# A change to a kernel

A Trainium2 kernel in raw Bass. Each change is traced through the code before it is run; then its result is given, and at the end why.

## The inputs

The reference program's inputs, by name, type and shape:

~~~text
x: float32 [32, 128, 128]
ctx_1024: float32 [32, 128, 128]
mask_BxS2_fk1: float32 [32, 128]
L0_xattn_Wq: float32 [128, 128]
L0_xattn_bq: float32 [128]
L0_xattn_Wk: float32 [128, 128]
L0_xattn_bk: float32 [128]
L0_xattn_Wv: float32 [128, 128]
L0_xattn_bv: float32 [128]
L0_xattn_Wo: float32 [128, 128]
L0_xattn_bo: float32 [128]
L0_ffn_gate_w: float32 [32, 128]
L0_ffn_w1: float32 [32, 128, 96]
L0_ffn_w3: float32 [32, 128, 96]
L0_ffn_w2: float32 [32, 96, 128]
L0_ffn_e_bias: float32 [32]
L1_xattn_Wq: float32 [128, 1024]
L1_xattn_Wk: float32 [128, 1024]
L1_xattn_Wv: float32 [128, 1024]
L1_xattn_Wo: float32 [1024, 128]
L1_ffn_gate_w: float32 [128, 8]
L1_ffn_w1: float32 [8, 128, 64]
L1_ffn_w3: float32 [8, 128, 64]
L1_ffn_w2: float32 [8, 64, 128]
L1_ffn_ws1: float32 [128, 128]
L1_ffn_ws3: float32 [128, 128]
L1_ffn_ws2: float32 [128, 128]
~~~

## The kernel

This version passes the check below. Parts that the changes do not touch are left out, as marked.

~~~python
import concourse.bass as bass
from concourse import mybir
from contextlib import ExitStack
import math
import numpy as np
F32 = mybir.dt.float32
F32R = mybir.dt.float32r
F16 = mybir.dt.float16
ACT = mybir.ActivationFunctionType
ALU = mybir.AluOpType
AX = mybir.AxisListType
B, S, D = 32, 128, 128
P = 128
H = 16
D0, D1 = D // H, 64
GB = 4
G = B // GB
# ... lines 18 to 54 left out
def attention(nc, mem, layer, bank, x_all, ctx_all, const, weights):
    c = Attn(layer)
    RW, HD = c.rows, c.hd
    NF = len(c.fills)
    T4 = GB * P
    def sb(name, shape, dt=F32):
        return mem.enter_context(nc.sbuf_tensor(f"{name}_l{layer}", shape, dt))
    def sem(name):
        return mem.enter_context(nc.semaphore(f"{name}_l{layer}"))
# ... lines 64 to 75 left out
    else:
        q_pad = sb("q_pad", [P, 2, c.nchunk, 4, T4], F16)
# ... lines 78 to 85 left out
    v_hi = sb("v_hi", [P, 2, GB, H, HD + 1], F16)
    v_lo = sb("v_lo", [P, 2, GB, H, HD + 1], F16)
    negmax = sb("negmax", [P, 2, P])
    negmax_t = sb("negmax_t", [P, 2, P], F16)
# ... lines 90 to 97 left out
    s_stats, s_mv, s_var, s_rstd, s_xhat, s_ctx = (sem(n) for n in ("stats", "mv", "var", "rstd", "xhat", "ctx"))
    s_fill, s_upper, s_lower = sem("fill"), sem("upper"), sem("lower")
    s_max_mm, s_max = sem("max_mm"), sem("max")
    s_nmt_mm, s_nmt = sem("nmt_mm"), sem("nmt")
    s_scores, s_exp, s_exp_hi, s_exp_lo = sem("scores"), sem("exp"), sem("exp_hi"), sem("exp_lo")
    s_pv, s_den, s_rden, s_att = sem("pv"), sem("den"), sem("rden"), sem("att")
    s_att_mm, s_att_t, s_out_mm, s_x = sem("att_mm"), sem("att_t"), sem("out_mm"), sem("x")
    s_set, s_vcol, s_qrow = sem("set"), sem("vcol"), sem("qrow")
    s_apart = sem("apart")
# ... lines 107 to 118 left out
    with nc.Block() as block:
        @block.tensor
        def _(pe):
            def fill(g, parity, i):
# ... lines 123 to 143 left out
                elif layer:
                    w_hi, w_lo = weights["wv"]
                    j, half = divmod(n, 2)
                    cols, tok = slice(half * 512, (half + 1) * 512), slice(j * P, (j + 1) * P)
# ... lines 148 to 150 left out
                else:
                    w_hi, w_lo = weights["wv"]
                    for j in range(GB):
                        oj, tok = o[:, j * D:(j + 1) * D], slice(j * P, (j + 1) * P)
# ... lines 155 to 159 left out
            def maxima(u, g, parity, t, wait):
# ... lines 161 to 165 left out
                tok = slice(j * P, (j + 1) * P)
                for i, (ch, row, _) in enumerate(c.unit(r)):
                    rows = slice(row, row + RW)
# ... lines 169 to 172 left out
            def transpose_maxima(b, j, wait):
# ... lines 174 to 176 left out
                nc.tensor.transpose(bank[TR_BANK][:, 0:P], negmax[:, j % 2, :], ident[:]).then_inc(s_nmt_mm, 1)
            def scores(u, b, parity, s, wait):
                j, r = divmod(s, NU)
                if r == 0:
                    pe.wait_ge(s_nmt, b + 1)
                if wait:
                    pe.wait_ge(s_exp_hi, u - 1)
                tok = slice(j * P, (j + 1) * P)
# ... lines 185 to 187 left out
                for i, (ch, row, _) in enumerate(c.unit(r)):
                    rows = slice(row, row + RW)
                    o = bank[T_BANK[r % 2]][:, i * P:(i + 1) * P]
                    if layer:
# ... lines 192 to 194 left out
                        nc.tensor.matmul(o, k_b[rows, parity, ch, tok], qa, start=False, stop=False)
                    sel = const["sel"][rows, (4 * r + i if layer == 0 else ch), :]
                    last_ = nc.tensor.matmul(o, sel, negmax_t[rows, j % 2, :], start=False, stop=layer == 1 or i == 3)
                last_.then_inc(s_scores, 1)
            def values(u, g, parity, s, wait):
                j, r = divmod(s, NU)
# ... lines 201 to 207 left out
                for i, (_, _, h) in enumerate(c.unit(r)):
                    o = bank[PV_BANK][:, i * (HD + 1):(i + 1) * (HD + 1)]
                    q = slice(i * P, (i + 1) * P)
                    nc.tensor.matmul(o, p_hi[:, r, q], v_hi[:, parity, j, h, :], start=True, stop=False)
                    nc.tensor.matmul(o, p_hi[:, r, q], v_lo[:, parity, j, h, :], start=False, stop=False)
                    last_ = nc.tensor.matmul(o, p_lo[:, r, q], v_hi[:, parity, j, h, :], start=False, stop=True)
                last_.then_inc(s_pv, 1)
# ... lines 215 to 222 left out
            def out(b):
                pe.wait_ge(s_att_t, b * c.natt + c.natt)
                n = H * HD // P
# ... lines 226 to 241 left out
            def body(g, parity, first, last):
                for s in range(US):
                    j, r = divmod(s, NU)
# ... lines 245 to 266 left out
            def tail():
                for n in range(LAG, 0, -1):
                    values(B * NU - n, G - 1, 1, US - n, wait=True)
# ... lines 270 to 274 left out
        def _(act):
            def fill(g, parity, i):
# ... lines 277 to 279 left out
                if kind in "xc":
                    nc.scalar.activation((x_hi if kind == "x" else c_hi)[:, :], o[:, :],
                                         ACT.Copy).then_inc(s_upper, 1)
                elif kind in "qk" and layer == 0:
                    m = "qk".index(kind)
                    nc.scalar.activation(rounded_qk[:, m, :], o[:, :], ACT.Identity,
                                         scale=const["low"][:, m:m + 1],
                                         bias=weights["low_bias"][:, 4 * m + n:4 * m + n + 1]).then_inc(s_upper, 1)
                elif kind in "qk":
                    nc.scalar.activation((q_a if kind == "q" else k_a)[:, parity, n, :], o[:, :],
                                         ACT.Copy).then_inc(s_upper, 1)
                elif layer:
                    j, half = divmod(n, 2)
                    nh = H // 2
                    nc.scalar.activation(v_hi[:, parity, j, half * nh:(half + 1) * nh, 0:HD],
                                         o[:, :].rearrange("p (h d) -> p h d", d=HD), ACT.Copy,
                                         scale=mask_g[:, parity, j:j + 1]).then_inc(s_upper, 1)
                else:
                    nc.scalar.activation(v_hi[:, parity, :, :, 0:HD].rearrange("p j h d -> p (j h) d"),
                                         o[:, :].rearrange("p (h d) -> p h d", d=HD), ACT.Copy).then_inc(s_upper, 1)
            def transposed_maxima(b, j):
                act.wait_ge(s_nmt_mm, b + 1)
                nc.scalar.activation(negmax_t[:, j % 2, :], bank[TR_BANK][:, 0:P], ACT.Copy).then_inc(s_nmt, 1)
            def exponentials(u, r, wait):
                act.wait_ge(s_scores, u + 1)
                if wait:
                    act.wait_ge(s_pv, u - NU + 1)
                nc.scalar.activation(probs[:, r, :], bank[T_BANK[r % 2]][:, :], ACT.Exp,
                                     scale=c.scale, bias=lift[:, :]).then_inc(s_exp, 1)
                nc.scalar.activation(p_hi[:, r, :], bank[T_BANK[r % 2]][:, :], ACT.Exp,
                                     scale=c.scale, bias=lift[:, :]).then_inc(s_exp_hi, 1)
            def transposed_att(b, n):
                act.wait_ge(s_att_mm, b * c.natt + n + 1)
                width = 512 if layer else P
                nc.scalar.activation(att_t[:, n * 512:n * 512 + width], bank[TR_BANK][:, 0:width],
                                     ACT.Copy).then_inc(s_att_t, 1)
# ... lines 316 to 322 left out
            def body(g, parity, first, last):
                for s in range(US):
                    j, r = divmod(s, NU)
# ... lines 326 to 345 left out
        def _(dve):
            def statistics(g):
                for j in range(GB):
                    last_ = nc.vector.bn_stats(stats[:, j, :], x_all[:, bass.ds((g * GB + j) * D, D)])
                last_.then_inc(s_stats, 1)
                dve.wait_ge(s_stats, g + 1)
                dve.sem_inc(s_apart, 1)
                for j in range(GB):
                    last_ = nc.vector.bn_aggr(meanvar[:, j, :], stats[:, j, :])
                last_.then_inc(s_mv, 1)
            def normalise(g):
                dve.wait_ge(s_rstd, g + 1)
                for j in range(GB):
                    last_ = nc.vector.tensor_scalar(xhat[:, j, :], x_all[:, bass.ds((g * GB + j) * D, D)],
                                                    meanvar[:, j, 0:1], rstd[:, j:j + 1],
                                                    ALU.subtract, ALU.mult)
                last_.then_inc(s_xhat, 1)
            def fill(g, parity, i):
# ... lines 364 to 366 left out
                if kind in "xc":
                    hi, lo = (x_hi, x_lo) if kind == "x" else (c_hi, c_lo)
                    last_ = nc.vector.tensor_tensor(lo[:, :], o[:, :], hi[:, :].bitcast(F32), ALU.subtract)
                elif kind in "qk" and layer == 0:
                    m = "qk".index(kind)
                    last_ = nc.vector.scalar_tensor_tensor(
                        q_row[:, :] if kind == "q" else k_a[:, parity, n, :], o[:, :],
                        weights["bias"][:, 4 * m + n:4 * m + n + 1], rounded_qk[:, m, :], ALU.add, ALU.subtract)
                    if kind == "q":
                        last_.then_inc(s_qrow, 1)
                        dve.wait_ge(s_qrow, g * c.nchunk + n + 1)
                        for part in range(4):
                            last_ = nc.vector.tensor_scalar(q_pad[:, parity, n, part, :], q_row[:, :],
                                                            const["quarter"][:, part:part + 1], None, ALU.mult)
                elif kind in "qk":
                    hi, lo = (q_a, q_b) if kind == "q" else (k_a, k_b)
                    last_ = nc.vector.tensor_tensor(lo[:, parity, n, :], o[:, :], hi[:, parity, n, :], ALU.subtract)
                elif layer:
                    j, half = divmod(n, 2)
                    heads = slice(half * (H // 2), (half + 1) * (H // 2))
                    last_ = nc.vector.scalar_tensor_tensor(
                        v_lo[:, parity, j, heads, 0:HD], o[:, :].rearrange("p (h d) -> p h d", d=HD),
                        mask_g[:, parity, j:j + 1], v_hi[:, parity, j, heads, 0:HD], ALU.mult, ALU.subtract)
                else:
                    last_ = nc.vector.tensor_tensor(
                        v_lo[:, parity, :, :, 0:HD].rearrange("p j h d -> p (j h) d"),
                        o[:, :].rearrange("p (h d) -> p h d", d=HD),
                        v_hi[:, parity, :, :, 0:HD].rearrange("p j h d -> p (j h) d"), ALU.subtract)
                last_.then_inc(s_lower, 1)
            def maxima(u, t):
                j, r = divmod(t, NU)
                dve.wait_ge(s_max_mm, u + 1)
                m0 = 4 * r if layer == 0 else c.unit(r)[0][1] + c.unit(r)[0][0]
                nc.vector.tensor_reduce(negmax[:, j % 2, m0:m0 + 4],
                                        bank[M_BANK[t % 2]][:, :].rearrange("p (a b) -> p a b", b=P),
                                        AX.X, ALU.max, negate=True).then_inc(s_max, 1)
            def attention_out(u, j, r):
                dve.wait_ge(s_pv, u + 1)
# ... lines 405 to 410 left out
                if layer == 0:
                    dst = att[:, j % 2, h0 * HD:(h0 + 4) * HD].rearrange("p (h d) -> p h d", d=HD)
                else:
                    dst = att[:, j % 2, :].rearrange("p (c n d) -> p c n d", n=c.npart, d=HD)
                    dst = dst[:, h0 // c.npart:h0 // c.npart + 4, h0 % c.npart, :]
                nc.vector.tensor_tensor(dst, o[:, :, 0:HD],
                                        rden[:, r % 2, :].unsqueeze(2).broadcast_to([P, 4, HD]),
# ... lines 418 to 422 left out
            def prologue():
                nc.vector.memset(negmax[:, :, :], 0.0)
                nc.vector.memset(v_lo[:, :, :, :, HD], 0.0)
                if layer == 0:
                    nc.vector.memset(v_hi[:, :, :, :, HD], 1.0)
                nc.vector.memset(lift[:, :], LN_LIFT).then_inc(s_set, 1)
                dve.wait_ge(s_set, 1)
                statistics(0)
# ... lines 431 to 435 left out
            def body(g, parity, first, last):
                for s in range(US):
                    j, r = divmod(s, NU)
                    b, u = g * GB + j, g * US + s
                    prev = not (first and j == 0)
                    if s == 0 and not last:
                        statistics(g + 1)
# ... lines 443 to 460 left out
        def _(pool):
            def deviation(g):
                pool.wait_ge(s_mv, g + 1)
                nc.gpsimd.tensor_tensor(vareps[:, :], meanvar[:, :, 1], const["eps"][:, :].broadcast_to([P, GB]),
                                        ALU.add).then_inc(s_var, 1)
                pool.wait_ge(s_var, (2 if layer else 1) * g + 1)
                nc.gpsimd.tensor_tensor((invdev if layer else rstd)[:, :], vareps[:, :],
                                        const["power"][:, :].broadcast_to([P, GB]),
# ... lines 469 to 474 left out
            def context(g, parity, wait, values=False):
# ... lines 476 to 483 left out
                nc.gpsimd.tensor_tensor(ctxm[:, :, :], step_tiles(ctx_all, g).rearrange("p (j d) -> p j d", d=D),
                                        columns.unsqueeze(2).broadcast_to([P, GB, D]),
                                        ALU.mult).then_inc(s_ctx, 1)
                if values:
                    pool.wait_ge(s_pv, US * (g - 1))
                    pool.sem_inc(s_apart, 1)
                nc.gpsimd.tensor_copy(mask_g[:, parity, :], columns)
                nc.gpsimd.tensor_copy(v_hi[:, parity, :, :, HD],
                                      columns.unsqueeze(2).broadcast_to([P, GB, H])).then_inc(s_vcol, 1)
            def lower_probs(u, r):
                pool.wait_ge(s_exp_hi, u + 1)
                nc.gpsimd.tensor_tensor(p_lo[:, r, :], probs[:, r, :], p_hi[:, r, :],
                                        ALU.subtract).then_inc(s_exp_lo, 1)
            def prologue():
                context(0, 0, wait=False)
                deviation(0)
            def body(g, parity, first, last):
                for s in range(US):
                    if s == 0 and not last:
                        deviation(g + 1)
                    lower_probs(g * US + s, s % NU)
# ... lines 505 to 523 stand in the diff
        return mem.enter_context(nc.sbuf_tensor(f"{name}_a0", shape, dt))
    def sem(name):
        return mem.enter_context(nc.semaphore(f"{name}_a0"))
    ident = const["ident"]
    xhat = sb("xhat", [P, GB, D])
    stats, meanvar = sb("stats", [P, GB, 6]), sb("meanvar", [P, GB, 2])
    vareps, rstd = sb("vareps", [P, GB]), sb("rstd", [P, GB])
# ... lines 531 to 548 stand in the diff
    s_rden, s_att, s_att_mm, s_att_t, s_out, s_x = (sem(n) for n in ("rden", "att", "att_mm", "att_t", "out", "x"))
# ... lines 550 to 597 stand in the diff
                    last_ = nc.tensor.matmul(T_BANK[:, 2 * (s % 2) + r % 2, :], k_x[:, par, r, tok], q_pad[:, par, r, :, tok],
                                             start=True, stop=True)
                last_.then_inc(s_sc, 1)
# ... lines 601 to 607 stand in the diff
                    pe.wait_ge(s_max, s)
                for r in (2 * j, 2 * j + 1):
                    for i in range(4):
                        last_ = nc.tensor.matmul(M_BANK[:, r % 2, i * P:(i + 1) * P], q_pad[:, par, r, i, tok],
                                                 k_x[:, par, r, tok], start=True, stop=True)
# ... lines 613 to 624 stand in the diff
                if j == 0 and b:
                    pe.wait_ge(s_x, b)
                for r in (2 * j, 2 * j + 1):
                    for i in range(4):
                        h = 4 * r + i
                        o = PV[:, h * (D0 + 1):(h + 1) * (D0 + 1)]
                        q = slice((4 * (r % 2) + i) * P, (4 * (r % 2) + i + 1) * P)
                        hi, lo = v_hi[:, par, b % GB, h, :], v_lo[:, par, b % GB, h, :]
# ... lines 633 to 635 left out
                last_.then_inc(s_pv, 1)
# ... lines 637 to 643 left out
            def fill(s):
                g, kind = fill_of(s)
                n = 5 * g + kind
                if n:
                    pe.wait_ge(s_lo, n)
                b = (s + LM0 - 2) // 2
                if 0 <= b < B:
                    pe.wait_ge(s_nmt, b + 1)
                if kind == 0:
                    pe.wait_ge(s_xhat, g + 1)
                if kind < 2:
                    for t in range(GB):
                        src = xhat[:, t, :] if kind == 0 else ctx_all[:, (g * GB + t) * D:(g * GB + t + 1) * D]
                        last_ = nc.tensor.transpose(F_BANK[:, t * P:(t + 1) * P], src, ident[:])
                elif kind < 4:
                    w_hi, w_lo = w["wq" if kind == 2 else "wk"]
                    m_hi, m_lo = (x_hi, x_lo) if kind == 2 else (c_hi, c_lo)
                    nc.tensor.matmul(F_BANK, w_hi[:, :], m_hi[:, :], start=True, stop=False)
                    nc.tensor.matmul(F_BANK, w_hi[:, :], m_lo[:, :], start=False, stop=False)
                    last_ = nc.tensor.matmul(F_BANK, w_lo[:, :], m_hi[:, :], start=False, stop=True)
                else:
                    w_hi, w_lo = w["wv"]
                    for t in range(GB):
                        o, tok = F_BANK[:, t * D:(t + 1) * D], slice(t * P, (t + 1) * P)
                        nc.tensor.matmul(o, c_hi[:, tok], w_hi[:, :], start=True, stop=False)
                        nc.tensor.matmul(o, c_hi[:, tok], w_lo[:, :], start=False, stop=False)
                        last_ = nc.tensor.matmul(o, c_lo[:, tok], w_hi[:, :], start=False, stop=True)
                last_.then_inc(s_fill, 1)
            for s in range(FIRST, LAST):
                even = s % 2 == 0
                if 0 <= s < NP:
                    scores(s)
                if not even and 0 <= s - 2 < NP:
                    values(s - 2)
                if even and 0 <= s + LM0 - 2 < NP:
                    transpose_maxima((s + LM0 - 2) // 2, s)
                if 0 <= s + LM0 < NP:
                    maxima(s + LM0)
                if even and 0 <= s - 4 < NP:
                    project((s - 4) // 2)
                if fill_of(s):
                    fill(s)
                if even and 0 <= s - 2 < NP:
                    values(s - 2)
                if not even and 0 <= s - 3 < NP:
                    transpose_att((s - 3) // 2)
        @block.scalar
        def _(act):
            def fill(s):
                g, kind = fill_of(s)
                n = 5 * g + kind
                act.wait_ge(s_fill, n + 1)
                if kind < 2:
# ... lines 697 to 710 stand in the diff
                even = s % 2 == 0
                if even and 0 <= s - 4 < NP:
                    b = (s - 4) // 2
                    act.wait_ge(s_att_mm, b + 1)
                    if b:
                        act.wait_ge(s_out, b)
                    nc.scalar.activation(att_t[:, :], ATT_T, ACT.Copy).then_inc(s_att_t, 1)
                if 0 <= s < NP:
                    act.wait_ge(s_sc, s + 1)
                    if s >= 2:
                        act.wait_ge(s_plo, s - 1)
                    if s >= RING0:
                        act.wait_ge(s_pv, s - RING0 + 1)
                    pair = T_BANK[:, 2 * (s % 2):2 * (s % 2) + 2, :].rearrange("p a n -> p (a n)")
                    nc.scalar.activation(probs[:, s % 2, :], pair, ACT.Exp, scale=scale)
                    nc.scalar.activation(p_hi[:, s % RING0, :], pair, ACT.Exp, scale=scale).then_inc(s_exp_hi, 1)
# ... lines 727 to 735 stand in the diff
        def _(dve):
            def statistics(g):
                for t in range(GB):
                    last_ = nc.vector.bn_stats(stats[:, t, :], x_all[:, (g * GB + t) * D:(g * GB + t + 1) * D])
                last_.then_inc(s_stats, 1)
                dve.wait_ge(s_stats, g + 1)
                if g:
                    dve.wait_ge(s_xhat, g)
                for t in range(GB):
                    last_ = nc.vector.bn_aggr(meanvar[:, t, :], stats[:, t, :])
                last_.then_inc(s_mv, 1)
            def lower(s):
                g, kind = fill_of(s)
                n = 5 * g + kind
                dve.wait_ge(s_hi, n + 1)
                if kind < 2:
                    hi, lo = (x_hi, x_lo) if kind == 0 else (c_hi, c_lo)
                    last_ = nc.vector.tensor_tensor(lo[:, :], F_BANK, hi[:, :].bitcast(F32), ALU.subtract)
                elif kind < 4:
                    m = kind - 2
                    t = (q_hl, k_hl)[m]
                    last_ = nc.vector.scalar_tensor_tensor(t[:, 1, :], F_BANK, w["bias"][:, m:m + 1], t[:, 0, :],
# ... lines 758 to 766 stand in the diff
                dve.wait_ge(s_mm, s + 1)
                if j == 0 and b >= 2:
                    dve.wait_ge(s_nmt_mm, b - 1)
                nc.vector.tensor_reduce(negmax[:, b % 2, 8 * j:8 * j + 8], M_BANK.rearrange("p r (i k) -> p (r i) k", k=P),
                                        AX.X, ALU.max, negate=True).then_inc(s_max, 1)
            def normalise(b):
                dve.wait_ge(s_pv, 2 * b + 2)
                o = PV[:, 0:H * (D0 + 1)].rearrange("p (h d) -> p h d", d=D0 + 1)
                nc.vector.reciprocal(rden[:, :], o[:, :, D0]).then_inc(s_rden, 1)
# ... lines 776 to 778 left out
                nc.vector.tensor_tensor(att[:, :].rearrange("p (h d) -> p h d", d=D0), o[:, :, 0:D0],
                                        rden[:, :].unsqueeze(2).broadcast_to([P, H, D0]),
# ... lines 781 to 785 left out
            nc.vector.memset(nothing[:, :], 0.0)
            nc.vector.memset(k_x[:, :, :, :], 1.0)
            nc.vector.memset(q_pad[:, 0, :, :, :], 0.0).then_inc(s_clear, 1)
            nc.vector.memset(v_lo[:, :, :, :, D0], 0.0)
            nc.vector.memset(v_hi[:, :, :, :, D0], 1.0).then_inc(s_set, 1)
            dve.wait_ge(s_set, 1)
            statistics(0)
            for s in range(FIRST, LAST):
                even = s % 2 == 0
                if not even and 0 <= s - 3 < NP:
                    normalise((s - 3) // 2)
                if 0 <= s + LM0 < NP:
                    maxima(s + LM0)
                if even and 0 <= s - 4 < NP:
# ... lines 800 to 807 stand in the diff
                pool.wait_ge(s_mv, g + 1)
                nc.gpsimd.tensor_tensor(vareps[:, :], meanvar[:, :, 1], const["eps"][:, :].broadcast_to([P, GB]),
                                        ALU.add).then_inc(s_var, 1)
                pool.wait_ge(s_var, g + 1)
                nc.gpsimd.tensor_tensor(rstd[:, :], vareps[:, :], const["power"][:, :].broadcast_to([P, GB]),
                                        ALU.pow).then_inc(s_rstd, 1)
                pool.wait_ge(s_rstd, g + 1)
                if g:
                    pool.wait_ge(s_fill, 5 * (g - 1) + 1)
                for t in range(GB):
                    last_ = nc.gpsimd.tensor_scalar(xhat[:, t, :], x_all[:, (g * GB + t) * D:(g * GB + t + 1) * D],
# ... lines 819 to 828 stand in the diff
                                            ALU.subtract).then_inc(s_plo, 1)
def load_and_split(nc, mem, pairs, plain):
    widest = max(hi.shape[1] for _, hi, _ in pairs)
    stage = [mem.enter_context(nc.sbuf_tensor(f"stage_{nc.next_id()}", [P, widest], F32)) for _ in range(2)]
    s_in = [mem.enter_context(nc.semaphore(f"staged_{nc.next_id()}")) for _ in pairs]
    s_plain = mem.enter_context(nc.semaphore(f"plain_{nc.next_id()}"))
    s_hi = mem.enter_context(nc.semaphore(f"split_upper_{nc.next_id()}"))
    s_lo = mem.enter_context(nc.semaphore(f"split_lower_{nc.next_id()}"))
    with nc.Block() as block:
        @block.sync
        def _(sp):
            for n, (src, hi, _) in enumerate(pairs):
                if n >= 2:
                    sp.wait_ge(s_lo, n - 1)
                sp.dma_start(shaped(stage[n % 2][:, 0:hi.shape[1]], src), src).then_inc(s_in[n], 16)
            for src, dst in plain:
                sp.dma_start(dst, src).then_inc(s_plain, 16)
            if plain:
                sp.wait_ge(s_plain, 16 * len(plain))
        @block.scalar
        def _(act):
            for n, (_, hi, _) in enumerate(pairs):
                act.wait_ge(s_in[n], 16)
                nc.scalar.activation(hi, stage[n % 2][:, 0:hi.shape[1]], ACT.Copy).then_inc(s_hi, 1)
        @block.vector
        def _(dve):
            for n, (_, hi, lo) in enumerate(pairs):
                dve.wait_ge(s_hi, n + 1)
                nc.vector.tensor_tensor(lo, stage[n % 2][:, 0:hi.shape[1]], hi.bitcast(F32),
                                        ALU.subtract).then_inc(s_lo, 1)
# ... lines 859 to 862 left out
def layer0_weights(nc, mem, bank, const, d, w, raw):
    s_raw, s_mm, s_hi, s_lo = (mem.enter_context(nc.semaphore(n)) for n in ("raw_in", "turned", "split_hi", "split_lo"))
    with nc.Block() as block:
        @block.sync
        def _(sp):
            for n in ("wq", "wk", "wv", "wo", "gate", "bv", "bo"):
                sp.dma_start(raw[n], d[n]).then_inc(s_raw, 16)
            sp.dma_start(w["bias"][:, 0:1], d["bq"]).then_inc(s_raw, 16)
            sp.dma_start(w["bias"][:, 1:2], d["bk"]).then_inc(s_raw, 16)
            sp.wait_ge(s_raw, 16 * 9)
        split = [("wq", P), ("wk", P), ("wv", P), ("gate", E0)]
        @block.tensor
        def _(pe):
            pe.wait_ge(s_raw, 16 * 9)
            for n, (name, rows) in enumerate(split + [("wo", P)]):
                nc.tensor.transpose(bank[n][:, 0:rows], raw[name], const["ident"][0:rows, 0:rows]).then_inc(s_mm, 1)
# ... lines 879 to 881 left out
        def _(act):
            for n, (name, width) in enumerate(split):
                act.wait_ge(s_mm, n + 1)
                nc.scalar.activation(w[name][0][:, :], bank[n][:, 0:width], ACT.Copy).then_inc(s_hi, 1)
            act.wait_ge(s_mm, 5)
            nc.scalar.activation(w["wo"][:, :], bank[4][:, 0:P], ACT.Copy).then_inc(s_hi, 1)
        @block.vector
        def _(dve):
            for n, (name, width) in enumerate(split):
                dve.wait_ge(s_hi, n + 1)
                nc.vector.tensor_tensor(w[name][1][:, :], bank[n][:, 0:width], w[name][0][:, :].bitcast(F32),
                                        ALU.subtract).then_inc(s_lo, 1)
            dve.wait_ge(s_mm, 6)
            nc.vector.tensor_tensor(w["bo"][0:1, :], bank[5][0:1, 0:D], raw["bo"], ALU.add)
def ffn(nc, mem, layer, bank, x_all, const, w, out):
# ... lines 897 to 901 left out
    def sb(name, shape, dt=F32):
        return mem.enter_context(nc.sbuf_tensor(f"{name}_f{layer}", shape, dt))
    def sem(name):
        return mem.enter_context(nc.semaphore(f"{name}_f{layer}"))
    def early(name, shape, dt=F32):
        return routing.enter_context(nc.sbuf_tensor(f"{name}_f{layer}", shape, dt))
# ... lines 908 to 924 left out
    s_stats, s_mv, s_var, s_rstd, s_xhat = (sem(n) for n in ("stats", "mv", "var", "rstd", "xhat"))
    s_tr, s_up, s_low, s_route = sem("tr"), sem("up"), sem("low"), sem("route")
# ... lines 927 to 931 left out
    with nc.Block() as block:
        @block.tensor
        def _(pe):
# ... lines 935 to 944 left out
            for g in range(G):
# ... lines 946 to 953 left out
            logits(G - 1, 0)
        @block.scalar
        def _(act):
            for g in range(G):
                act.wait_ge(s_tr, g + 1)
                nc.scalar.activation(x_hi[:, g * 512:(g + 1) * 512], bank[g % 2][:, :], ACT.Copy).then_inc(s_up, 1)
            act.wait_ge(s_route, G)
# ... lines 961 to 965 left out
        def _(dve):
# ... lines 967 to 974 left out
            def lower(g):
                dve.wait_ge(s_up, g + 1)
                nc.vector.tensor_tensor(x_lo[:, g * 512:(g + 1) * 512], bank[g % 2][:, :],
                                        x_hi[:, g * 512:(g + 1) * 512].bitcast(F32), ALU.subtract).then_inc(s_low, 1)
            norm(0)
            for g in range(G):
                if g + 1 < G:
# ... lines 982 to 985 left out
                for t in range(nt):
                    last_ = nc.vector.tensor_scalar(xhat[:, g % 2, t, :],
                                                    x_all[:, (g * nt + t) * D:(g * nt + t + 1) * D],
                                                    meanvar[:, g % 2, t, 0:1], rstd[:, g % 2, t:t + 1],
                                                    ALU.subtract, ALU.mult)
# ... lines 991 to 993 left out
            lower(G - 1)
        @block.gpsimd
        def _(pool):
            for g in range(G):
# ... lines 998 to 1001 left out
                nc.gpsimd.tensor_tensor(rstd[:, g % 2, :], vareps[:, g % 2, :],
                                        const["power"][:, :].broadcast_to([P, nt]), ALU.pow).then_inc(s_rstd, 1)
    s_c, s_ct, s_cu = sem("choice"), sem("comb_tr"), sem("comb_up")
    s_comb = sem("comb")
    with nc.Block() as block:
        @block.vector
        def _(dve):
# ... lines 1009 to 1017 left out
            if layer == 0:
                after(nc.vector.tensor_tensor(biased[:, :, 0:ne], score[:, :, :],
                                              w["ebias"][:, :].unsqueeze(1).broadcast_to([P, B, ne]), ALU.add))
# ... lines 1021 to 1034 left out
            for h in range(2):
                if layer:
                    nc.vector.memset(comb[:, :, h * half + ne:h * half + half], 1.0)
                last_ = nc.vector.tensor_tensor(comb[:, :, h * half:h * half + ne], score[:, :, :],
                                                total[:, :].unsqueeze(2).broadcast_to([P, B, ne]), ALU.mult)
            last_.then_inc(s_comb, 1)
            for g in range(G):
                dve.wait_ge(s_cu, g + 1)
                nc.vector.tensor_tensor(comb_t[0:2 * half, g * 512:(g + 1) * 512], bank[g % 2][0:2 * half, :],
                                        comb_up[:, g % 2, :].bitcast(F32), ALU.subtract).then_inc(s_ct, 1)
        @block.tensor
        def _(pe):
            pe.wait_ge(s_comb, 1)
            for g in range(G):
# ... lines 1049 to 1055 left out
        def _(act):
            for g in range(G):
                act.wait_ge(s_tr, G + g + 1)
                if g >= 2:
                    act.wait_ge(s_ct, g - 1)
                nc.scalar.activation(comb_up[:, g % 2, :], bank[g % 2][0:2 * half, :], ACT.Copy,
# ... lines 1062 to 1070 left out
    s_g, s_silu, s_u, s_cm, s_a, s_wh, s_wl, s_y, s_yt, s_ytr, s_x, s_hid = (
        sem(n) for n in ("gate_mm", "silu", "up_mm", "comb_mm", "weighed", "weighed_hi", "weighed_lo", "down", "y_t",
                         "y_tr", "x", "hid"))
    s_store = sem("store")
    GATE, UP, CB, YB, TB = [bank[0], bank[1]], [bank[2], bank[3]], [bank[4], bank[5]], bank[6], bank[7]
    def steps(loop, body):
        body(0, 0, True)
        body(1, 1, False)
        with loop(1, G // 2) as pair:
            body(2 * pair, 0, False)
            body(2 * pair + 1, 1, False)
    with nc.Block() as block:
        @block.tensor
        def _(pe):
            def up(g, k, parity, first):
# ... lines 1086 to 1090 left out
                for (hi, lo), dst, done in ((w["w1"], GATE[n], s_g), (w["w3"], UP[n], s_u)):
                    if done is s_u and not (first and k < 2):
                        pe.wait_ge(s_hid, g * nc_ + k - 1)
                    nc.tensor.matmul(dst[:, :], hi[:, a], x1, start=True, stop=False)
                    nc.tensor.matmul(dst[:, :], lo[:, a], x1, start=False, stop=False)
                    nc.tensor.matmul(dst[:, :], hi[:, a], x2, start=False, stop=True).then_inc(done, 1)
# ... lines 1097 to 1129 left out
            for k in range(nc_ - 2, nc_):
                down(G - 1, k, 1, False)
            back(G - 1, 1, False)
        @block.scalar
        def _(act):
            def upper(g, k, parity, first):
# ... lines 1136 to 1139 left out
                nc.scalar.activation(w_hi[:, slot, :], weighted[:, (parity * nc_ + k) % 2, :],
                                     ACT.Copy).then_inc(s_wh, 1)
            def result(g, parity, first):
# ... lines 1143 to 1145 left out
                nc.scalar.activation(y_t[:, parity, :], YB[:, :], ACT.Copy).then_inc(s_yt, 1)
# ... lines 1147 to 1160 left out
            upper(G - 1, nc_ - 1, 1, False)
            result(G - 1, 1, False)
        @block.vector
        def _(dve):
# ... lines 1165 to 1183 left out
            add(G - 1)
        @block.gpsimd
        def _(pool):
            def body(g, parity, first):
                for k in range(nc_):
                    n, slot = g * nc_ + k, (parity * nc_ + k) % ring
                    pool.wait_ge(s_wh, n + 1)
                    nc.gpsimd.tensor_tensor(w_lo[:, slot, :], weighted[:, (parity * nc_ + k) % 2, :],
                                            w_hi[:, slot, :].bitcast(F32), ALU.subtract).then_inc(s_wl, 1)
            steps(pool.Fori, body)
        if out is not None:
            @block.sync
            def _(sp):
                for g in range(G):
                    sp.wait_ge(s_x, g + 1)
                    sp.dma_start(out[:, g * GB:(g + 1) * GB, :],
                                 x_all[:, g * GB * D:(g + 1) * GB * D].rearrange("p (b d) -> p b d", d=D)).then_inc(s_store, 16)
                sp.wait_ge(s_store, 16 * G)
def program(nc, a, out, spill):
    with ExitStack() as mem:
        def sb(name, shape, dt=F32):
            return mem.enter_context(nc.sbuf_tensor(name, shape, dt))
        psum = mem.enter_context(nc.psum_tensor("psum", [P, 8, 512], F32))
        bank = [psum[:, i, :] for i in range(8)]
# ... lines 1208 to 1220 left out
        with nc.Block() as block:
            @block.sync
            def _(sp):
                for dst, src in ((const["ident"][:, :], a["c_ident"]), (maskt[:, :], a["mask_BxS2_fk1"]),
# ... lines 1225 to 1229 left out
                    sp.dma_start(dst, src).then_inc(s_in, 16)
# ... lines 1231 to 1244 left out
        with ExitStack() as scope:
            def sc(name, shape, dt=F32):
                return scope.enter_context(nc.sbuf_tensor(name, shape, dt))
            w = {n: (sc(f"{n}0_hi", [P, P], F32R), sc(f"{n}0_lo", [P, P], F32R)) for n in ("wq", "wk", "wv")}
            w |= {"wo": sc("wo0", [P, D]), "bias": sc("bias0", [P, 2]), "bo": bo0, "gate": gate0}
            raw = {n: sc(f"raw_{n}", [P, P])[:, :] for n in ("wq", "wk", "wv", "wo")}
            raw |= {"gate": sc("raw_gate", [E0, P])[:, :], "bv": sc("raw_bv", [P, 1])[:, :], "bo": sc("raw_bo", [1, D])[:, :]}
            layer0_weights(nc, scope, bank, const,
                           {"wq": a["L0_xattn_Wq"], "wk": a["L0_xattn_Wk"], "wv": a["L0_xattn_Wv"],
                            "wo": a["L0_xattn_Wo"], "gate": a["L0_ffn_gate_w"],
                            "bq": a["L0_xattn_bq"].unsqueeze(1), "bk": a["L0_xattn_bk"].unsqueeze(1),
                            "bv": a["L0_xattn_bv"].unsqueeze(1), "bo": a["L0_xattn_bo"].unsqueeze(0)}, w, raw)
            attention0(nc, scope, psum, x_all, ctx_all, const, w, spill)
        with ExitStack() as scope:
            def sc(name, shape, dt=F32):
                return scope.enter_context(nc.sbuf_tensor(name, shape, dt))
# ... lines 1261 to 1274 left out
        with ExitStack() as scope:
            def sc(name, shape, dt=F32):
                return scope.enter_context(nc.sbuf_tensor(name, shape, dt))
            w = {n: (sc(f"{n}1_hi", [P, H * D1], F32R), sc(f"{n}1_lo", [P, H * D1], F32R)) for n in ("wq", "wk", "wv")}
            w["wo"] = sc("wo1", [P, H * D1 // P, D])
            const["sel"] = scope.enter_context(nc.sbuf_tensor("sel1", [P, 8, P], F16))
# ... lines 1281 to 1287 left out
        with ExitStack() as scope:
            def sc(name, shape, dt=F32):
                return scope.enter_context(nc.sbuf_tensor(name, shape, dt))
# ... lines 1291 to 1309 left out
def round_constant(nc, mem, t, name, dram):
    raw = mem.enter_context(nc.sbuf_tensor(name + "_raw", list(t.shape), F32))
    s = mem.enter_context(nc.semaphore(name + "_in"))
    with nc.Block() as block:
        @block.sync
        def _(sp):
            sp.dma_start(raw[:], dram).then_inc(s, 16)
        @block.scalar
        def _(act):
            act.wait_ge(s, 16)
            nc.scalar.activation(t[:], raw[:], ACT.Copy)
def constants():
    f = np.float32
    ident = np.eye(P, dtype=f)
    rows = np.arange(P)
    sel1 = np.zeros((P, 8, P), f)
    for m in range(8):
        sel1[rows % 64 == m, m, :] = 1
# ... lines 1328 to 1337 left out
            "c_pick0": pick0, "c_pick1": pick1,
            "c_low_comb0": (np.arange(64) >= 32).astype(f)[:, None],
            "c_low_comb1": (np.arange(32) >= 16).astype(f)[:, None]}
def kernel(**inputs):
    import concourse.bacc as bacc
    from concourse.bass_utils import run_bass_kernel_spmd
    nc = bacc.Bacc("TRN2", target_bir_lowering=False, num_devices=1)
    arrays = {n: np.ascontiguousarray(v) for n, v in inputs.items()}
# ... lines 1346 to 1352 stand in the diff
~~~

## The check

Each version is built for the chip and then run in the instruction-level simulator with its race detector on. The run must end, and the outputs must be finite and agree with the reference within bounds. A version can fail by a data race, a semaphore race, a deadlock, NaN or inf, wrong values, a read of memory that it has not written, or a refusal by the build. The simulator fills memory that was never written with NaN and refuses most reads of bytes that still belong to an earlier tile.

## Change 1, to the kernel above

~~~diff
--- before.py
+++ after.py
@@ -505,19 +505,21 @@
                     if s == 0 and not last:
                         context(g + 1, 1 - parity, wait=True, values=not first)
             steps(pool.Fori, prologue, body, lambda: None)
-LM0 = 4
+LM0 = 6
 RING0 = 4
-SPREADS = 21
+FILL0 = 14
+NB0 = 3
+SPREADS = 13
 def fill_of(s):
-    g, at = divmod(s + 11, 8)
+    g, at = divmod(s + FILL0, 8)
     if at < 5 and 0 <= g < G:
         return g, at
     return None
 def fills_before(s):
-    return sum(1 for t in range(-11, s) if fill_of(t))
+    return sum(1 for t in range(-FILL0, s) if fill_of(t))
 def attention0(nc, mem, psum, x_all, ctx_all, const, w, dram):
     NP = 2 * B
-    FIRST, LAST = -11, NP + 4
+    FIRST, LAST = -FILL0, NP + 4
     scale = float(np.float32(1.0) / np.sqrt(np.float32(D0)))
     lifted = LN_LIFT / scale
     def sb(name, shape, dt=F32):
@@ -531,18 +533,20 @@
     x_hi, x_lo = sb("x_hi", [P, 512], F32R), sb("x_lo", [P, 512], F32R)
     c_hi, c_lo = sb("c_hi", [P, 512], F32R), sb("c_lo", [P, 512], F32R)
     q_hl, k_hl = sb("q_hl", [P, 2, 512], F16), sb("k_hl", [P, 2, 512], F16)
-    q_pad, k_x = sb("q_pad", [P, 2, 4, 4, 512], F16), sb("k_x", [P, 2, 4, 512], F16)
-    nothing = sb("nothing", [1, 512], F16)
-    v_hi, v_lo = sb("v_hi", [P, 2, GB, H, D0 + 1], F16), sb("v_lo", [P, 2, GB, H, D0 + 1], F16)
-    negmax, negmax_t = sb("negmax", [P, 2, H]), sb("negmax_t", [H, 2, P], F16)
+    q_pad, k_x = sb("q_pad", [P, NB0, 4, 4, 512], F16), sb("k_x", [P, NB0, 4, 512], F16)
+    nothing = sb("nothing", [1, 1536], F16)
+    v_hi, v_lo = sb("v_hi", [P, NB0, GB, H, D0 + 1], F16), sb("v_lo", [P, NB0, GB, H, D0 + 1], F16)
+    negmax, negmax_t = sb("negmax", [P, 2, H]), sb("negmax_t", [H, 4, P], F16)
     probs = sb("probs", [P, 2, 1024])
     p_hi, p_lo = sb("p_hi", [P, RING0, 1024], F16), sb("p_lo", [P, RING0, 1024], F16)
     rden, att, att_t = sb("rden", [P, H]), sb("att", [P, D]), sb("att_t", [P, D])
+    narrow_q, narrow_k = dram
     T_BANK, M_BANK, PV, F_BANK = psum[:, 0:4, :], psum[:, 4:6, :], psum[:, 6, :], psum[:, 7, :]
     ATT_T, OUT = PV[:, 144:272], PV[:, 272:400]
     s_set, s_stats, s_mv, s_var, s_rstd, s_xhat = (sem(n) for n in ("set", "stats", "mv", "var", "rstd", "xhat"))
     s_fill, s_hi, s_lo = sem("fill"), sem("hi"), sem("lo")
-    s_spill, s_spread, s_row = sem("spill"), sem("spread"), (sem("row_even"), sem("row_odd"))
+    s_spill_q, s_spill_k, s_spread = sem("spill_q"), sem("spill_k"), sem("spread")
+    s_row = [sem(f"row_{n}") for n in range(4)]
     s_clear = sem("clear")
     s_mm, s_max, s_nmt_mm, s_nmt = sem("max_mm"), sem("max"), sem("nmt_mm"), sem("nmt")
     s_sc, s_exp_hi, s_plo, s_pv = sem("scores"), sem("exp_hi"), sem("p_lo"), sem("pv")
@@ -550,48 +554,55 @@
     with nc.Block() as block:
         @block.sync
         def _(sp):
-            def spill(g, m):
-                sp.wait_ge(s_lo, 5 * g + 3 + m)
-                if g:
-                    sp.wait_ge(s_spread, SPREADS * 16 * (g - 1) + (17 * 16 if m == 0 else SPREADS * 16))
-                sp.dma_start(dram[m, g % 2], (q_hl, k_hl)[m][:, :, :]).then_inc(s_spill, 16)
-            def spread(g, m):
-                sp.wait_ge(s_spill, 32 * g + 16 * m + 16)
+            def spill_queries(g):
+                sp.wait_ge(s_lo, 5 * g + 3)
                 if g >= 2:
-                    sp.wait_ge(s_sc, 8 * (g - 2) + 8)
-                halves = dram[m, g % 2].rearrange("(r p) l n -> l p r n", p=32)
-                if m == 0:
-                    for t in range(4):
-                        for i in range(4):
-                            skip = int(t == 3 and i == 0)
-                            dst = q_pad[32 * i + t + 4 * skip:32 * i + 32:4, g % 2, :, i, :]
-                            sp.dma_start(dst, halves[t // 2, 8 * i + skip:8 * i + 8]).then_inc(s_spread, 16)
-                    rows = q_pad[3:4, g % 2, :, :, :].rearrange("o r i n -> o (r i) n")
-                    sp.dma_start(rows, nothing[:, :].unsqueeze(1).broadcast_to([1, H, 512])).then_inc(s_spread, 16)
-                else:
-                    for t in range(4):
-                        skip = int(t == 3)
-                        sp.dma_start(k_x[t + 4 * skip::4, g % 2, :, :], halves[t % 2, skip:32]).then_inc(s_spread, 16)
+                    sp.wait_ge(s_spread, SPREADS * 16 * (g - 1))
+                sp.dma_start(narrow_q[g % 2], q_hl[:, :, :]).then_inc(s_spill_q, 16)
+            def spill_keys(g):
+                sp.wait_ge(s_lo, 5 * g + 4)
+                sp.dma_start(narrow_k[g % 2], k_hl[:, :, :]).then_inc(s_spill_k, 16)
+            def spread_queries(g):
+                sp.wait_ge(s_spill_q, 16 * g + 16)
+                if g >= NB0:
+                    sp.wait_ge(s_sc, 8 * (g - NB0) + 8)
+                halves = narrow_q[g % 2].rearrange("(r i d) l n -> i (d l) r n", r=4, i=4)
+                for i in range(4):
+                    for t in range(2):
+                        sp.dma_start(q_pad[32 * i + t:32 * i + 32:2, g % NB0, :, i, :], halves[i]).then_inc(s_spread, 16)
+                others = q_pad[3:4, g % NB0, :, 1:4, :].rearrange("o r i n -> o r (i n)")
+                sp.dma_start(others, nothing[:, :].unsqueeze(1).broadcast_to([1, 4, 1536])).then_inc(s_spread, 16)
+            def spread_keys(g):
+                sp.wait_ge(s_spill_k, 16 * g + 16)
+                halves = narrow_k[g % 2].rearrange("(r p) l n -> l p r n", p=32)
+                for t in range(4):
+                    skip = int(t == 3)
+                    sp.dma_start(k_x[t + 4 * skip::4, g % NB0, :, :], halves[t % 2, skip:32]).then_inc(s_spread, 16)
             def maxima_row(b):
                 sp.wait_ge(s_nmt, b + 1)
                 tok = slice(b % GB * P, (b % GB + 1) * P)
-                dst = q_pad[3:4, b // GB % 2, :, :, tok].rearrange("o r i n -> o (r i) n")
-                sp.dma_start(dst, negmax_t[:, b % 2, :]).then_inc(s_row[b % 2], 16)
-            sp.wait_ge(s_clear, 2)
+                dst = q_pad[3:4, b // GB % NB0, :, :, tok].rearrange("o r i n -> o (r i) n")
+                sp.dma_start(dst, negmax_t[:, b % 4, :]).then_inc(s_row[b % 4], 16)
+            sp.wait_ge(s_clear, 3)
             for s in range(FIRST, LAST):
                 if s % 2 == 0 and 0 <= s + LM0 - 2 < NP:
                     maxima_row((s + LM0 - 2) // 2)
-                if (f := fill_of(s - 1)) and f[1] in (2, 3):
-                    spread(f[0], f[1] - 2)
-                if (f := fill_of(s)) and f[1] in (2, 3):
-                    spill(f[0], f[1] - 2)
+                g, at = divmod(s + FILL0, 8)
+                if at == 3 and 0 <= g < G:
+                    spill_queries(g)
+                if at == 4 and 0 <= g < G:
+                    spill_keys(g)
+                if at == 5 and 0 <= g < G:
+                    spread_queries(g)
+                if at == 6 and 0 <= g < G:
+                    spread_keys(g)
         @block.tensor
         def _(pe):
             def scores(s):
                 b, j = divmod(s, 2)
                 tok = slice(b % GB * P, (b % GB + 1) * P)
-                par = b // GB % 2
-                pe.wait_ge(s_row[b % 2], 16 * (b // 2 + 1))
+                par = b // GB % NB0
+                pe.wait_ge(s_row[b % 4], 16 * (b // 4 + 1))
                 if s >= 2:
                     pe.wait_ge(s_exp_hi, s - 1)
                 for r in (2 * j, 2 * j + 1):
@@ -601,7 +612,7 @@
             def maxima(s):
                 b, j = divmod(s, 2)
                 tok = slice(b % GB * P, (b % GB + 1) * P)
-                par = b // GB % 2
+                par = b // GB % NB0
                 if s % 8 == 0:
                     pe.wait_ge(s_spread, SPREADS * 16 * (s // 8 + 1))
                 if s >= 1:
@@ -613,12 +624,14 @@
                 last_.then_inc(s_mm, 1)
             def transpose_maxima(b, s):
                 pe.wait_ge(s_max, 2 * b + 2)
+                if b:
+                    pe.wait_ge(s_nmt, b)
                 if n := fills_before(s):
                     pe.wait_ge(s_lo, n)
                 nc.tensor.transpose(F_BANK[0:H, 0:P], negmax[:, b % 2, :], ident[:]).then_inc(s_nmt_mm, 1)
             def values(s):
                 b, j = divmod(s, 2)
-                par = b // GB % 2
+                par = b // GB % NB0
                 if s % 8 == 0:
                     pe.wait_ge(s_lo, 5 * (s // 8) + 5)
                 pe.wait_ge(s_plo, s + 1)
@@ -697,14 +710,16 @@
                     nc.scalar.activation((x_hi if kind == 0 else c_hi)[:, :], F_BANK, ACT.Copy).then_inc(s_hi, 1)
                 elif kind < 4:
                     m = kind - 2
-                    if g:
-                        act.wait_ge(s_spill, 32 * (g - 1) + 16 * m + 16)
+                    if g and m == 0:
+                        act.wait_ge(s_spill_q, 16 * g)
+                    if g and m == 1:
+                        act.wait_ge(s_spill_k, 16 * g)
                     nc.scalar.activation((q_hl, k_hl)[m][:, 0, :], F_BANK, ACT.Identity,
                                          bias=w["bias"][:, m:m + 1]).then_inc(s_hi, 1)
                 else:
-                    if g >= 2:
-                        act.wait_ge(s_pv, 8 * (g - 2) + 8)
-                    nc.scalar.activation(v_hi[:, g % 2, :, :, 0:D0].rearrange("p j h d -> p (j h) d"),
+                    if g >= NB0:
+                        act.wait_ge(s_pv, 8 * (g - NB0) + 8)
+                    nc.scalar.activation(v_hi[:, g % NB0, :, :, 0:D0].rearrange("p j h d -> p (j h) d"),
                                          F_BANK.rearrange("p (h d) -> p h d", d=D0), ACT.Copy).then_inc(s_hi, 1)
             act.wait_ge(s_set, 1)
             for s in range(FIRST, LAST):
@@ -727,9 +742,9 @@
                 if even and 0 <= s + LM0 - 2 < NP:
                     b = (s + LM0 - 2) // 2
                     act.wait_ge(s_nmt_mm, b + 1)
-                    if b >= 2:
-                        act.wait_ge(s_row[b % 2], 16 * (b // 2))
-                    nc.scalar.activation(negmax_t[:, b % 2, :], F_BANK[0:H, 0:P], ACT.Copy, bias=lifted).then_inc(s_nmt, 1)
+                    if b >= 4:
+                        act.wait_ge(s_row[b % 4], 16 * (b // 4))
+                    nc.scalar.activation(negmax_t[:, b % 4, :], F_BANK[0:H, 0:P], ACT.Copy, bias=lifted).then_inc(s_nmt, 1)
                 if fill_of(s):
                     fill(s)
         @block.vector
@@ -758,9 +773,9 @@
                                                            ALU.add, ALU.subtract)
                 else:
                     last_ = nc.vector.tensor_tensor(
-                        v_lo[:, g % 2, :, :, 0:D0].rearrange("p j h d -> p (j h) d"),
+                        v_lo[:, g % NB0, :, :, 0:D0].rearrange("p j h d -> p (j h) d"),
                         F_BANK.rearrange("p (h d) -> p h d", d=D0),
-                        v_hi[:, g % 2, :, :, 0:D0].rearrange("p j h d -> p (j h) d"), ALU.subtract)
+                        v_hi[:, g % NB0, :, :, 0:D0].rearrange("p j h d -> p (j h) d"), ALU.subtract)
                 last_.then_inc(s_lo, 1)
             def maxima(s):
                 b, j = divmod(s, 2)
@@ -800,8 +815,8 @@
                     add((s - 4) // 2)
                 if fill_of(s):
                     lower(s)
-                if s % 8 == 2 and (s + 14) // 8 < G:
-                    statistics((s + 14) // 8)
+                if s % 8 == 7 and (s + 17) // 8 < G:
+                    statistics((s + 17) // 8)
         @block.gpsimd
         def _(pool):
             def normal(g):
@@ -819,10 +834,11 @@
                                                     meanvar[:, t, 0:1], rstd[:, t:t + 1], ALU.subtract, ALU.mult)
                 last_.then_inc(s_xhat, 1)
             nc.gpsimd.memset(q_pad[:, 1, :, :, :], 0.0).then_inc(s_clear, 1)
+            nc.gpsimd.memset(q_pad[:, 2, :, :, :], 0.0).then_inc(s_clear, 1)
             normal(0)
             for s in range(FIRST, LAST):
-                if s % 8 == 3 and (s + 13) // 8 < G:
-                    normal((s + 13) // 8)
+                if s % 8 == 0 and (s + 16) // 8 < G:
+                    normal((s + 16) // 8)
                 if 0 <= s < NP:
                     pool.wait_ge(s_exp_hi, s + 1)
                     nc.gpsimd.tensor_tensor(p_lo[:, s % RING0, :], probs[:, s % 2, :], p_hi[:, s % RING0, :],
@@ -1346,7 +1362,8 @@
     arrays.update(constants())
     args = {n: nc.dram_tensor(n, v.shape, F32, kind="ExternalInput").ap() for n, v in arrays.items()}
     out = nc.dram_tensor("out", (B, S, D), F32, kind="ExternalOutput").ap()
-    spill = nc.dram_tensor("spill", (2, 2, P, 2, 512), F16, kind="Internal").ap()
+    spill = (nc.dram_tensor("narrow_q", (2, P, 2, 512), F16, kind="Internal").ap(),
+             nc.dram_tensor("narrow_k", (2, P, 2, 512), F16, kind="Internal").ap())
     program(nc, args, out, spill)
     r = run_bass_kernel_spmd(nc, [arrays], core_ids=[0])
     return r.results[0]["out"]
~~~

### Trace

1. The diff, in order.
- Constants: LM0 goes 4 to 6, fills start at -14, NB0 = 3, SPREADS goes 21 to 13.
- Buffers: `q_pad`, `k_x`, `v_hi`, `v_lo` get three slots, `negmax_t` four, `nothing` 1536 elements.
- Semaphores: `s_spill` becomes `s_spill_q` and `s_spill_k`; `s_row` has four members.
- Sync queue: spill and spread are split by operand. Queries use eight DMAs plus one zero row; keys use four. `s_clear` is awaited at 3.
- PE: slots mod 3, rows mod 4, an added `s_nmt` wait in `transpose_maxima`.
- ACT and DVE: spill waits split, V slots mod 3, `negmax_t` mod 4.
- Statistics and `normal` move to other steps; Pool gains a memset of slot 2.
- DRAM: two tensors `narrow_q`, `narrow_k`.

2. Is SPREADS right? Queries issue 4*2 + 1 = 9, keys 4, so 13, or 208 increments a group.

3. Does the merged query spread put the same bytes in place? The old code sent `halves[t // 2, 8i + d]` to partition 32i + t + 4d. The new source row is 2d + l, with destination 32i + t + 2(2d + l) = 32i + t + 4d + 2l, t in 0..1. Old t = t + 2l, so l = old t // 2. The DRAM row is 32r + 8i + d in both. Strides of d (1024) and l (512) merge. Each side is [16, 4, 512].

4. The old code skipped partition 3 at i = 0; the new one fills it with the lower half of one query component. Does that spoil anything? `k_x` partition 3 stays 1.0, since the key spread at t = 3 starts at partition 7 and the memset covers all slots. The maxima products of head i = 0 therefore gain a small term that is the same for every key. The row maximum shifts by that tiny amount. Before scores, `maxima_row` replaces partition 3 for all r, i, so scores do not contain it. Numerator and denominator share the shift and it cancels. Blocks i = 1..3 receive zeros through `others`, 4 x 1536 contiguous elements. The two writes touch disjoint i, so they do not overlap.

5. Who clears slot 2? `nc.gpsimd.memset(q_pad[:, 2, ...])` increments `s_clear`; with slot 1 and DVE's slot 0 the total is 3, the awaited value. `nothing` and `k_x` memsets precede DVE's increment on its strict FIFO queue. V column memsets cover every slot.

6. Can a wait on `s_spread` be met by mixed groups? For group g the sync steps are 8g-11 spill q, 8g-10 spill k, 8g-9 spread q, 8g-8 spread k. The row of step 8g-10 is b = 4g-3, and that of 8g-12 is b = 4g-4, both in group g-1. Each waits `s_nmt`, which follows PE maxima that waited 208g. So all spreads through g-1 have landed before group g spills or spreads. For g = 1: row 0 at step -4, spill q at -3, 208 already reached. For g = 7: spill at 45, row 24 at step 44, 1456 reached. The full-count rule for DMA in the Trainium skill's DMA page is met.

7. `spill_keys` has no wait for the reader of `narrow_k[g % 2]`. Is that a DRAM race? The reader is `spread_keys(g-2)`. By step 6 it completed before row b = 4g-4 was issued, and the spill stands later on the same queue. Ordered.

8. Reuse of `q_pad` and `k_x` slot g % 3: `spread_queries(g)` waits `s_sc` >= 8(g-3)+8. For g = 3 that is 8, all scores of group 0. Maxima precede scores on PE, whose matmuls complete in program order. Those scores also waited their rows, so the row writes to partition 3 landed. Keys stand behind that wait on the sync queue. For g = 7 the value is 40, scores of step 39, against sync step 47.

9. `negmax_t`: b = 4 waits `s_row[0]` >= 16, row 0. b = 31 waits `s_row[3]` >= 112, rows 3..27, seven of them. Scores for b = 31 wait 128. Row b+4 is issued only after ACT waited for row b, so increments cannot mix. The row write follows `s_nmt`, hence `s_max` 2b+2 and the finished maxima reads of those columns.

10. `q_hl` and `k_hl`: ACT waits 16g on its own spill semaphore before rewriting. Spills wait `s_lo` 5g+3 and 5g+4, which match kinds 2 and 3. DVE's half follows `s_hi`.

11. F_BANK is shared by fills and maxima transposes. The first transpose is at s = -4; `fills_before(-4)` counts five fills of group 0 and steps -6, -5: 7, and PE waits `s_lo` 7. The fill at -4 waits `s_nmt` 1, and that at -3 the same. Where no fill lies between transposes, the added `s_nmt` >= b protects the ACT read of b-1. ACT takes the maxima before the fill in each step, so this gives no cycle.

12. V slots: the kind 4 fill of group 3 waits `s_pv` 8, all of group 0. Values of group g wait `s_lo` 5g+5, filled at step 8g-10. DVE follows `s_hi`, so it inherits the ACT wait.

13. Normalisation: `statistics(1)` at s = -9, `normal(1)` at -8, PE fill of kind 0 at -6. Group 2 takes -1, 0, 2. Group 7 takes 39, 40, 42. `statistics(g)` waits `s_xhat` g, from the previous `normal`; `normal(g)` waits `s_fill` 5(g-1)+1. `add` touches group g from step 8g+4, long after its reads and chained through the fill. No group is skipped.

14. Is there a cycle? PE maxima of group g at step 8g-6 needs sync step 8g-8, whose row needs PE step 8g-8 and ACT behind it. Scores(s) needs the row of sync step s-4. Spill q at 8g-11 needs DVE step 8g-12. ACT's `s_row` wait at step s needs sync step s-8. Pool's `normal` at 8g-16 needs DVE step 8g-17, which needs no later Pool work. Every edge points backwards or within a step in consistent order.

15. Space: `q_pad` adds 16384 bytes, `k_x` 4096, V 2304, `nothing` 2048, `negmax_t` 512. The printed attention0 buffers come to about 112,700 bytes, and `x_all` and `ctx_all` add about 32 KiB, well under the 208 KiB usable. DMA operands are SBUF or DRAM, with partition steps in dim 0 only.

16. No step found a fault. The riskiest new access is the unguarded write of `narrow_k`; it closes by `sp.wait_ge(s_nmt, b + 1)` behind PE's `pe.wait_ge(s_spread, SPREADS * 16 * (s // 8 + 1))`. The altered partition 3 closes by cancellation. The forecast is a pass, with residual doubt over left-out lines.

Verdict before the run: it passes the check (chance of passing: 87 in 100).

### Result

The version passed the check. It also gave the right result on a Trainium2 chip.

## Why change 1 passed

A near version failed with a data race:

~~~text
PsumBankConflict: PSUM bank conflict (core 0): PE WRITE(psum) and the earlier Activation READ(psum) both use PSUM bank 7, partitions 0-31, and nothing orders them: the earlier instruction is Activation instruction #20 and engine PE is only synchronized with Activation instructions through #19.
Prior Instruction I-3434 : ACT Activation wait:S[nmt_mm_a0]>=3 out=[dt.float16@negmax_t_a0_set+256:[[512, 16], [1, 128]]] in=[dt.float32@psum_set+3584:[[4096, 16], [1, 128]], 11.763097922939412, 1, 0] func=ActivationFunctionType.Copy  update:S[nmt_a0]++1
[cut]
~~~

From that version to this one:

~~~diff
--- before.py
+++ after.py
@@ -625,4 +625,6 @@
             def transpose_maxima(b, s):
                 pe.wait_ge(s_max, 2 * b + 2)
+                if b:
+                    pe.wait_ge(s_nmt, b)
                 if n := fills_before(s):
                     pe.wait_ge(s_lo, n)
~~~

The place most likely to break is bank 7, where `F_BANK` serves both the fills and the maxima transposes. With `LM0 = 6`, transpose b stands at s = 2b-4. Transposes b = 2 (s = 0) and b = 3 (s = 2) have no fill between them, because `fill_of` gives `at` 6 and 7 at s = 0 and 1, and the fill of s = 2 follows the transpose. So no fill's `s_nmt` wait comes between them. Of the rows, `scores(2)` waits only for row 1.

The near version failed there. The message names the ACT copy with `S[nmt_mm_a0]>=3`, which is b = 2 into slot 2 (offset 256), against a PE write to bank 7. PE was synchronised only through ACT #19, likely the step 0 `p_hi` exponential that `scores(2)` awaits; the PE write is likely the b = 3 transpose. The added `pe.wait_ge(s_nmt, b)` demands 3 there, so the copy has finished.

In the old kernel, with `LM0 = 4`, the same gap (s = 2 to 4) was closed by `scores(4)`. It waited for `s_row` of b = 2, issued after `s_nmt` 3, before transpose b = 3 in the same step. The longer lead removed that cover. The rule, in the message and the Trainium skill's PSUM page, is that two engines touching one bank and quadrant must be ordered.

The trace in hindsight. The forecast was right. Step 11 decided it: it saw that where no fill lies between transposes, the added `s_nmt` >= b protects the ACT read of b-1. It did not name the pair, which is b = 2 and 3, nor that scores had protected it under the old lead. One false detail: step 14, "Scores(s) needs the row of sync step s-4", holds for even s; for odd s the row is at s-5, still backwards. The recounted 13 spreads, 208 increments, the narrow_k order and about 112,700 bytes stand. The passing run agrees with step 4's cancellation at partition 3 and with the slot reuse in steps 7 to 9. Some fills and waits lie in lines left out.

To carry over. When a change lengthens the lead of one stage that shares a PSUM bank, list each pair of consecutive writes to that bank and find the wait that covers the reader between them, since a wait in another stage may have covered it only at the old lead.
